# A change to a kernel

A Trainium2 kernel in raw Bass. Each change is traced through the code before it is run; then its result is given, and at the end why.

## The inputs

From the reference program:

~~~python
kernel_name = 'mk_gnn_ffn_d2_gnn_r8_5d7cdc'
~~~

The reference program's inputs, by name, type and shape:

~~~text
x: float32 [1250, 1024]
src: int32 [21250]
dst: int32 [21250]
L0_gnn_W_self0: float32 [1024, 1024]
L0_gnn_W_neigh0: float32 [1024, 1024]
L0_gnn_b0: float32 [1024]
L0_gnn_W_self1: float32 [1024, 1024]
L0_gnn_W_neigh1: float32 [1024, 1024]
L0_gnn_b1: float32 [1024]
L0_ffn_G1_R: float32 [1, 32, 4, 32]
L0_ffn_G2_R: float32 [4, 16, 1, 16]
L0_ffn_G1_I: float32 [1, 32, 4, 32]
L0_ffn_G2_I: float32 [4, 16, 1, 16]
L0_ffn_bias_real: float32 [512]
L0_ffn_bias_imag: float32 [512]
L1_gnn_W: float32 [1024, 1024]
L1_gnn_a: float32 [1, 2048]
L1_ffn_norm_weight: float32 [1024]
L1_ffn_router_weight: float32 [8, 1024]
L1_ffn_gate_up_weight: float32 [8, 704, 1024]
L1_ffn_down_weight: float32 [8, 1024, 352]
L1_ffn_residual_alpha: float32 []
~~~

## The kernel

This version passes the check below. Parts that the changes do not touch are left out, as marked.

~~~python
import numpy as np
import concourse.bass as bass
from concourse import mybir
from contextlib import ExitStack
F32 = mybir.dt.float32
F32R = mybir.dt.float32r
ALU = mybir.AluOpType
ACT = mybir.ActivationFunctionType
AX = mybir.AxisListType
N, P, D = 1250, 125, 1024
T, K, H = N // P, D // 128, D // 2
BASE = 16512
# ... lines 13 to 16 left out
WH_AT = RAW_AT + W_BYTES
WL_AT = WH_AT + W_BYTES
GH_AT = WL_AT + W_BYTES
GL_AT = GH_AT + G_BYTES
# ... lines 21 to 23 left out
HANDED_AT = CONST_AT - 5024
# ... lines 25 to 34 left out
class Consts:
# ... lines 36 to 44 left out
    def load_slice(self, eng, w, n):
        slot = n % self.SLOTS
        rows = w[n % K * 128:(n % K + 1) * 128, :]
# ... lines 48 to 56 stand in the diff
    def __init__(self, nc, const, ctx, weights, wh, wl, gh, gl, counts, scores):
        self.nc, self.const, self.weights = nc, const, weights
        self.wh, self.wl, self.gh, self.gl, self.scores = wh, wl, gh, gl, scores
# ... lines 60 to 63 left out
        local = Map(nc, RAW_AT, "dense")
# ... lines 65 to 68 left out
        self.x_own = local("x_own", [P, D])
# ... lines 70 to 72 left out
        local = Map(nc, self.unfold_at, "dense")
# ... lines 74 to 76 left out
        local = Map(nc, LOCAL_AT, "dense")
        self.counts = [counts, Map(nc, local.at, "dense")("counts", [P, T, P], F32R)]
# ... lines 79 to 88 left out
        local = Map(nc, GL_AT, "dense_ffn")
        local.at = GL_AT + G_BYTES - 6 * 4 * D
# ... lines 91 to 93 left out
        self.ffn_y = [local(f"y{u}", [P, D]) for u in range(2)]
    def load_slice(self, eng, n):
        self.const.load_slice(eng, self.weights[n // K], n)
class WeightSlices:
    def __init__(self, nc, d, name, index, before):
        sem = lambda s: nc.alloc_semaphore(f"{name}_{s}")
        self.d, self.index, self.before = d, index, before
        self.next_unfolded = index + 1 == d.UNFOLDED
        self.high, self.low, self.used = sem("w_high"), sem("w_low"), sem("w_used")
    def convert(self, act, k):
# ... lines 104 to 109 left out
        act.activation(d.wh[:, k, :], d.raw[:, n % d.SLOTS, :], ACT.Copy).then_inc(self.high, 1)
# ... lines 111 to 117 left out
    def split(self, dve, k):
        d, n = self.d, self.index * K + k
        dve.wait_ge(self.high, k + 1)
        dve.tensor_tensor(d.wl[:, k, :], d.raw[:, n % d.SLOTS, :], d.wh[:, k, :].bitcast(F32), ALU.subtract).then_inc(self.low, 1)
class Aggregate:
    def __init__(self, nc, d, name, index, before, xt_in, counts_by_src, counts_loaded, bias, residual, out):
        sem = lambda s: nc.alloc_semaphore(f"{name}_{s}")
        self.d, self.before, self.after = d, before, None
        if before is not None:
            before.after = self
        self.xt_in, self.counts_by_src, self.counts_loaded = xt_in, counts_by_src, counts_loaded
        self.bias, self.residual, self.out = bias, residual, out
# ... lines 130 to 132 left out
        self.x_loaded = sem("x_loaded")
# ... lines 134 to 138 left out
        self.mean_ready = sem("mean_ready")
# ... lines 140 to 153 stand in the diff
            u = (t + 1) % 2 if isinstance(t, int) else side
            if not first:
                if not isinstance(t, int) or t + 1 < T:
                    sp.wait_ge(self.agg_ready, 2 * t)
                    load_counts(sp, d.counts[u], self.counts_by_src, self.counts_loaded[u], t + 1)
# ... lines 159 to 166 left out
            if first:
                load_counts(sp, d.counts[1], self.counts_by_src, self.counts_loaded[1], 1)
            sp.dma_start(d.xt[1][:, :, :, :].bitcast(F32),
                         self.xt_in[bass.ds(t, 1), :, :, :, :].rearrange("o p a k n -> (o p) a k n")).then_inc(self.xt_loaded, 16)
            if self.residual is not None:
                if not first:
# ... lines 173 to 179 stand in the diff
        if self.before is None:
# ... lines 181 to 191 left out
    def gpsimd(self, pool):
# ... lines 193 to 197 left out
        def tile(t):
            for j in range(2):
# ... lines 200 to 206 stand in the diff
                    pool.tensor_tensor(d.mean[j][:, :], d.mean[j][:, :], d.x_own[:, cols], ALU.add).then_inc(self.mean_ready, 1)
# ... lines 208 to 214 left out
    def scalar(self, act):
# ... lines 216 to 223 left out
        def scale(t, u):
            act.wait_ge(self.y_ready, 2 * t)
            act.wait_ge(self.agg_ready, 2 * t + 2)
            for j in range(2):
                act.activation(d.mean[j][:, :], d.agg[u][j][0:P, :], ACT.Copy,
                               scale=d.dinv[:, bass.ds(t, 1)]).then_inc(self.mean_scaled, 1)
# ... lines 230 to 248 left out
    def add(self, dve, t, u):
        d = self.d
        for j in range(2):
# ... lines 252 to 258 stand in the diff
            self.w.split(dve, k)
        if self.before is not None:
            self.before.vector_tail(dve)
        self.w.split(dve, K - 1)
        if self.before is None:
# ... lines 264 to 270 left out
        self.add(dve, T - 1, 1)
# ... lines 272 to 278 stand in the diff
            for j in range(2):
                cols = slice(j * H, (j + 1) * H)
# ... lines 281 to 332 left out
class Project:
    def __init__(self, nc, d, name, index, before, rows, result, normalize=False, relu=False, xt_out=None,
                 bias=None, out=None, score_w=None, counts_ahead=None, unfold=None):
        sem = lambda s: nc.alloc_semaphore(f"{name}_{s}")
        self.d, self.before, self.after = d, before, None
        before.after = self
        self.rows, self.result, self.normalize, self.relu = rows, result, normalize, relu
# ... lines 340 to 342 left out
        self.x_loaded = [sem(f"x_loaded{u}") for u in range(2)]
# ... lines 344 to 364 left out
        if result == "residual":
            self.biased_ready = sem("biased_ready")
            self.y_ready = sem("y_ready")
            self.y_stored = [sem(f"y_stored{u}") for u in range(2)]
# ... lines 369 to 373 left out
    def xn_of(self, u):
# ... lines 375 to 381 stand in the diff
        eng.wait_ge(self.xt_low, T)
    def load(self, sp, t, u, pair):
# ... lines 384 to 390 left out
        else:
            sp.wait_ge(self.turned_ready, t - 1)
            if self.result == "residual":
# ... lines 394 to 400 stand in the diff
                     self.d.xt[u][:, :, :, :].bitcast(F32)).then_inc(self.xt_stored[u], 16)
    def sync(self, sp):
        def step(pair, u):
            self.load(sp, pair * 2 + (u + 2), u, pair + 1)
            if self.xt_out is not None:
# ... lines 406 to 434 left out
            pool.tensor_tensor(d.rstd[u][:, :], d.rstd[u][:, :], d.power[:, :], ALU.pow).then_inc(self.rstd_ready, 1)
# ... lines 436 to 442 stand in the diff
    def gpsimd(self, pool):
        if self.unfold is not None:
            self.unfold_all(pool)
        if self.result == "residual":
# ... lines 447 to 449 left out
        if self.normalize:
# ... lines 451 to 453 left out
            for u in range(2):
# ... lines 455 to 461 stand in the diff
# ... lines 462 to 466 left out
    def unfold_all(self, pool):
# ... lines 468 to 470 left out
        local = Map(self.d.nc, self.d.unfold_at, "unfold")
# ... lines 472 to 479 left out
        for part in range(2):
            pool.dma_start(first[:, part, :, :, :].rearrange("p k c b -> p k (c b)"),
                           train1[part].rearrange("(k p) n -> p k n", p=128)).then_inc(self.trains_loaded, 16)
            pool.dma_start(second[:, part, :, :].rearrange("p c e -> p (c e)"), train2[part]).then_inc(self.trains_loaded, 16)
# ... lines 484 to 487 left out
        with pool.Fori(0, KT) as k:
            done = [0]
            def then(ins):
                done[0] += 1
                ins.then_inc(self.unfold_step, 1)
                pool.wait_ge(self.unfold_step, steps * k + done[0])
# ... lines 494 to 506 left out
            for src, i, j in ((w_part[0], 0, 0), (w_part[0], 1, 1), (w_part[1], 0, 1), (minus, 1, 0)):
                pool.dma_start(w_out[bass.ds(k * 128 + i * H, 128), j * H:(j + 1) * H], src[:, :]).then_inc(self.unfold_stored, 16)
# ... lines 509 to 522 left out
    def result_high(self, act, t, u):
        d = self.d
        for j in range(2):
            if self.result == "residual":
                continue
            act.wait_ge(self.acc_ready, 2 * t + j + 1)
            act.activation(d.gh[0:P, bass.ds(t, 1), j * H:(j + 1) * H].rearrange("p o n -> p (o n)"),
                           d.own[u][j][0:P, :], ACT.Copy).then_inc(self.acc_high, 1)
# ... lines 531 to 537 stand in the diff
            self.before.scalar_scale_last(act)
# ... lines 539 to 544 left out
        self.turn_high(act, 1, 1, 0)
# ... lines 546 to 552 stand in the diff
                self.store_y(act, pair * 2 + u, u)
# ... lines 554 to 556 left out
        if self.after is None:
            self.scalar_tail(act)
    def scalar_tail(self, act):
        self.result_high(act, T - 1, 1)
# ... lines 561 to 567 stand in the diff
            dve.bn_stats(d.stats[u][:, 6 * j:6 * j + 6], d.x[u][:, j * H:(j + 1) * H]).then_inc(self.stats_ready, 1)
        dve.wait_ge(self.stats_ready, 2 * t + 2)
        dve.memset(d.waits[:, :], 0.0)
        dve.bn_aggr(d.moments[u][:, :], d.stats[u][:, :]).then_inc(self.moments_ready, 1)
    def apply(self, dve, t, u):
        d = self.d
        if not self.normalize:
            return
        dve.wait_ge(self.rstd_ready, t + 1)
        if self.result == "residual":
            if isinstance(t, int) and t == 0:
                dve.wait_ge(self.before.agg_ready, 2 * T)
            else:
                dve.wait_ge(self.turned_ready, t)
        dve.tensor_scalar(self.xn_of(u)[:, :], d.x[u][:, :], d.moments[u][:, 0:1], d.rstd[u][:, 0:1],
                          ALU.subtract, ALU.mult).then_inc(self.xn_ready, 1)
# ... lines 584 to 596 left out
    def result_of(self, dve, t, u, pair):
        d = self.d
        for j in range(2):
            cols = slice(j * H, (j + 1) * H)
            if self.result == "residual":
# ... lines 602 to 608 stand in the diff
                if self.result == "scores":
                    for c in range(2):
                        dve.wait_ge(self.scored, 4 * t)
                        dve.tensor_tensor_reduce(d.products[j][:, c, :], d.own[u][j][0:P, :], d.att_row[:, c, cols],
                                                 1.0, 0.0, ALU.mult, ALU.add,
# ... lines 614 to 616 left out
                dve.tensor_tensor(low, d.own[u][j][0:P, :], high.bitcast(F32), ALU.subtract).then_inc(self.acc_free, 1)
# ... lines 618 to 648 left out
    def turn(self, pe, t, u, pair):
        d = self.d
# ... lines 651 to 657 stand in the diff
            pe.wait_ge(self.xt_low, t)
        for k in range(K):
            ins = pe.transpose(d.turned[k // 4][:, k % 4, :], self.xn_of(u)[:, k * 128:(k + 1) * 128], d.ident)
            if k == K - 1:
                ins.then_inc(self.turned_ready, 1)
    def tensor(self, pe):
# ... lines 664 to 680 left out
        def products(t, u, j, first):
            if not first:
                pe.wait_ge(self.y_ready if self.result == "residual" else self.acc_free, 2 * t + j - 3)
# ... lines 684 to 688 left out
        def products_last():
            pe.wait_ge(self.y_ready if self.result == "residual" else self.acc_free, 2 * T - 4)
# ... lines 691 to 756 left out
CHUNKS = 168
STEP = 4
RING = 16
COLUMNS = CHUNKS + STEP
NONE = 2047
CLOSE = 8
WINDOW = 50
WINDOWS = N // WINDOW
WQ = WINDOW * T
WINDOW_SLOT = [0, 1, 0, 1, 2]
def count_project_phase(nc, name, const, edges_dst_chunks, edges_src_cols, edges_dst_cols, first_w, next_w, rows, xt_out,
# ... lines 768 to 773 left out
    with ExitStack() as ctx:
        ps = lambda s, shape: ctx.enter_context(nc.psum_tensor(f"{name}_{s}", shape, F32))
        local = Map(nc, RAW_AT, name)
        hot_row = local("hot_row", [128, RING, WQ], F16)
        hot_column = local("hot_column", [128, RING, P + 3], F16)
        local.at = max(local.at, RAW_AT + 4 * D * (const.SLOTS + 1))
        by_dst_last = Map(nc, local.at, name)("by_dst_last", [P, N])
        row_in = [local(f"row_in{i}", [128, COLUMNS]) for i in range(3)]
        iota = local("iota", [128, WQ], F16)
        base = local("base", [128, WINDOWS])
        row_no = local("row_no", [128, COLUMNS])
        column_no = local("column_no", [128, COLUMNS])
        bounds = local("bounds", [1, WINDOWS], I32)
# ... lines 787 to 794 left out
        by_dst = local("by_dst", [P, N])
        assert local.at <= WH_AT, local.at
        local = Map(nc, LOCAL_AT, name)
        xt = [local(f"xt{u}", [128, 2, K, P], F32R) for u in range(2)]
        by_src = [local(f"by_src{u}", [P, T, P], F32R) for u in range(2)]
# ... lines 800 to 803 left out
        local = Map(nc, GH_AT, name)
        iota_i = local("iota_i", [128, WQ], I32)
        base_i = local("base_i", [128, WINDOWS], I32)
        chunks_i = local("chunks_i", [CHUNKS // 2, 2, EDGE_TILE], I32)
# ... lines 808 to 816 stand in the diff
        below_last, after_first = local("below_last", [WINDOWS, CHUNKS]), local("after_first", [WINDOWS, CHUNKS])
        node_i = local("node_i", [WINDOWS, 2], I32)
        node = local("node", [WINDOWS, 2])
        begun, inside = local("begun", [WINDOWS, CHUNKS]), local("inside", [WINDOWS, CHUNKS])
        first_of, last_of = local("first_of", [WINDOWS, CHUNKS]), local("last_of", [WINDOWS, CHUNKS])
        first, after, last, packed = (local(s, [WINDOWS, 1]) for s in ("first", "after", "last", "packed"))
        assert local.at <= GH_AT + row_nine, local.at
        w_raw = Map(nc, GL_AT, name)("w_raw", [128, K, D])
        ident = const.ident
        counted = [ps(f"counted{b}", [128, 512]) for b in range(2)]
# ... lines 827 to 840 left out
        packed_up = sem("packed_up")
        bounds_ready = sem("bounds_ready")
        x_loaded = [sem(f"x_loaded{u}") for u in range(2)]
# ... lines 844 to 861 left out
        dst_stored = sem("dst_stored")
        src_stored = [sem(f"src_stored{u}") for u in range(2)]
        deg_ready = sem("deg_ready")
        deg_step = sem("deg_step")
        w_high = sem("w_high")
        w_low = sem("w_low")
        fixed = lambda t: isinstance(t, int)
# ... lines 869 to 877 left out
        def window_of(eng, v, q):
            w = eng.value_load(bounds[0:1, bass.ds(q * 5 + v, 1)], min_val=256, max_val=CHUNKS * 256 + CHUNKS - 1)
            return w & 255, w >> 8
        block = ctx.enter_context(nc.Block())
# ... lines 882 to 896 stand in the diff
                             xt[u][:, :, :, :].bitcast(F32)).then_inc(xt_stored[u], 16)
                if not fixed(t) or t + 2 < T:
                    sp.wait_ge(turned_ready, t + 1)
                    load_x(t + 2, u)
# ... lines 901 to 914 stand in the diff
        def _(pool):
            pool.iota(const.square[:, :], pattern=[[1, 128]], base=0, channel_multiplier=-1).then_inc(const_made, 1)
            pool.memset(const.power[:, :], -0.5).then_inc(const_made, 1)
            pool.memset(const.eps[:, :], 1e-5).then_inc(const_made, 1)
            pool.iota(below_last_i[:, :], pattern=[[1, 2], [2, CHUNKS // 2]], base=1 - CHUNKS, channel_multiplier=0).then_inc(made, 1)
            pool.iota(after_first_i[:, :], pattern=[[1, 2], [2, CHUNKS // 2]], base=1, channel_multiplier=0).then_inc(made, 1)
            pool.iota(node_i[:, :], pattern=[[WINDOW, 2]], base=0, channel_multiplier=WINDOW).then_inc(made, 1)
            pool.iota(iota_i[:, :], pattern=[[1, WQ]], base=0, channel_multiplier=0).then_inc(made, 1)
            pool.iota(base_i[:, :], pattern=[[WQ, WINDOWS]], base=0, channel_multiplier=0).then_inc(made, 1)
# ... lines 924 to 929 left out
            def degree(t, u):
# ... lines 931 to 933 left out
                pool.tensor_tensor(const.dinv[:, bass.ds(t, 1)], deg_two[u][:, :], deg_parts[u][:, 2:3], ALU.add).then_inc(deg_ready, 1)
# ... lines 935 to 944 left out
        def _(act):
            def turn(t, u, q):
                act.wait_ge(turned_ready, t + 1)
                if not (fixed(t) and t < 2):
                    act.wait_ge(acc_ready, 2 * t - 2)
                    act.wait_ge(xt_stored[u], 16 * q)
                for r in range(2):
                    act.activation(xt[u][:, 0, 4 * r:4 * r + 4, :], turned[r][:, :, :], ACT.Copy).then_inc(xt_high, 1)
            def evict(v, q):
# ... lines 954 to 960 stand in the diff
                    ins.then_inc(by_src_ready, 1)
            def round_of(t, u, q, r):
                k0, kn = ROUNDS[r]
# ... lines 964 to 970 stand in the diff
                               ACT.Copy, accum_out=deg_parts[u][:, r:r + 1]).then_inc(by_dst_ready, 1)
            def high(t, j):
                act.wait_ge(acc_ready, 2 * t + j + 1)
                act.activation(gh[0:P, bass.ds(t, 1), j * H:(j + 1) * H].rearrange("p o n -> p (o n)"),
# ... lines 975 to 1013 left out
            for i in range(W_PARTS):
                ks = slice(i * K // W_PARTS, (i + 1) * K // W_PARTS)
                act.dma_start(w_raw[:, ks, :], parts[:, ks, :]).then_inc(w_loaded[i], 16)
            for k in range(K):
# ... lines 1018 to 1021 left out
                act.activation(wh[:, k, :], w_raw[:, k, :], ACT.Copy).then_inc(w_high, 1)
            tiles(act, step)
        @block.vector
        def _(dve):
            n = [0]
            def then(ins, wait=True):
                n[0] += 1
                ins.then_inc(step_done, 1)
                if wait:
                    dve.wait_ge(step_done, n[0])
# ... lines 1032 to 1038 stand in the diff
                dve.memset(waits[:, :], 0.0)
                dve.bn_aggr(moments[u][:, :], stats[u][:, :]).then_inc(moments_ready, 1)
            def apply(t, u):
                dve.wait_ge(rstd_ready, t + 1)
                dve.tensor_scalar(x[u][:, :], x[u][:, :], moments[u][:, 0:1], rstd[u][:, 0:1],
                                  ALU.subtract, ALU.mult).then_inc(xn_ready, 1)
            def turn(t, u):
                for r in range(2):
                    dve.wait_ge(xt_high, 2 * t + r + 1)
                    ins = dve.tensor_tensor(xt[u][:, 1, 4 * r:4 * r + 4, :], turned[r][:, :, :],
                                            xt[u][:, 0, 4 * r:4 * r + 4, :].bitcast(F32), ALU.subtract)
                ins.then_inc(xt_low, 1)
            def low(t, j):
                dve.wait_ge(acc_high, 2 * t + j + 1)
                part = lambda g: g[0:P, bass.ds(t, 1), j * H:(j + 1) * H].rearrange("p o n -> p (o n)")
                dve.tensor_tensor(part(gl), acc[j][0:P, :], part(gh).bitcast(F32), ALU.subtract).then_inc(acc_free, 1)
            def rows_in(v, w):
                dve.tensor_scalar(row_in[WINDOW_SLOT[v]][:, :], row_no[:, :], base[:, bass.ds(w, 1)], None,
                                  ALU.subtract).then_inc(row_in_ready, 1)
            def hots(v, q):
# ... lines 1059 to 1062 left out
                with dve.Fori(begin, end, STEP) as c:
                    quarter = dve.snap(dve.snap(done) & (RING - STEP))
                    dve.wait_ge(hot_free, dve.snap(done) + STEP)
                    columns, rows = hot_column[:, bass.ds(quarter, STEP), :], hot_row[:, bass.ds(quarter, STEP), :]
                    of_column, of_row = column_no[:, bass.ds(c, STEP)], rows_of[:, bass.ds(c, STEP)]
                    for h in range(STEP):
                        dve.tensor_scalar(columns[:, h, 0:P], iota[:, 0:P], of_column[:, h:h + 1], None, ALU.is_equal)
                        dve.tensor_scalar(rows[:, h, :], iota[:, :], of_row[:, h:h + 1], None, ALU.is_equal).then_inc(hot_ready, 1)
# ... lines 1071 to 1073 left out
            def step(t, u, q):
# ... lines 1075 to 1091 left out
                low(t, 1)
# ... lines 1093 to 1098 stand in the diff
            dve.wait_ge(chunks_loaded, 16)
# ... lines 1100 to 1104 left out
            then(dve.tensor_copy(after_first[:, :], after_first_i[:, :]), False)
# ... lines 1106 to 1111 stand in the diff
            then(dve.tensor_scalar(begun[:, :], least_row[:, :], node[:, 1:2], None, ALU.is_lt))
            then(dve.scalar_tensor_tensor(inside[:, :], most_row[:, :], node[:, 0:1], begun[:, :], ALU.is_ge, ALU.mult))
            then(dve.tensor_tensor(first_of[:, :], below_last[:, :], inside[:, :], ALU.mult), False)
            then(dve.tensor_tensor(last_of[:, :], after_first[:, :], inside[:, :], ALU.mult))
            then(dve.tensor_reduce(first[:, :], first_of[:, :], AX.X, ALU.min), False)
            then(dve.tensor_reduce(last[:, :], last_of[:, :], AX.X, ALU.max))
            then(dve.tensor_scalar(first[:, :], first[:, :], float(CHUNKS - 1), None, ALU.add))
            then(dve.tensor_scalar(after[:, :], first[:, :], 1.0, None, ALU.add))
# ... lines 1120 to 1149 stand in the diff
            hots(0, 0)
# ... lines 1151 to 1156 left out
        def _(pe):
            pe.wait_ge(consts, 2)
            pe.sem_inc(hot_free, RING)
            done = pe.alloc_register(f"{name}_hot_used")
            pe.reg_mov(done, 0)
            def turn(t, u):
                pe.wait_ge(xn_ready, t + 1)
                pe.wait_ge(xt_low, t)
                for k in range(K):
                    ins = pe.transpose(turned[k // 4][:, k % 4, :], x[u][:, k * 128:(k + 1) * 128], ident[0:P, 0:P])
                ins.then_inc(turned_ready, 1)
            def count(v, q):
# ... lines 1169 to 1173 left out
                with pe.Fori(begin, end, STEP):
                    quarter = pe.snap(pe.snap(done) & (RING - STEP))
                    columns, rows = hot_column[:, bass.ds(quarter, STEP), :], hot_row[:, bass.ds(quarter, STEP), :]
                    pe.wait_ge(hot_ready, pe.snap(done) + STEP)
# ... lines 1178 to 1249 left out
            pe.matmul(counted[1][0:1, 0:WINDOWS], packed[:, :], ident[0:WINDOWS, 0:WINDOWS], start=True, stop=True).then_inc(packed_up, 1)
            turn(0, 0)
            pe.wait_ge(bounds_ready, 1)
            tiles(pe, step)
    def stored_rows(eng):
        for u in range(2):
# ... lines 1256 to 1263 stand in the diff
    EXPERTS = 8
# ... lines 1265 to 1268 left out
    with ExitStack() as ctx:
        ps = lambda s, shape: ctx.enter_context(nc.psum_tensor(f"{name}_{s}", shape, F32))
        local = Map(nc, RAW_AT, name)
        counts = [local(f"counts{u}", [P, T, P]) for u in range(2)]
# ... lines 1273 to 1283 left out
        local = Map(nc, LOCAL_AT, name)
        token = [local(f"token{u}", [P, D]) for u in range(2)]
# ... lines 1286 to 1310 left out
        counts_loaded = [sem(f"counts_loaded{u}") for u in range(2)]
        x_loaded = [sem(f"x_loaded{u}") for u in range(2)]
# ... lines 1313 to 1338 left out
        base_stored = [sem(f"base_stored{u}") for u in range(2)]
        token_stored = [sem(f"token_stored{u}") for u in range(2)]
# ... lines 1341 to 1348 left out
        fixed = lambda t: isinstance(t, int)
        block = ctx.enter_context(nc.Block())
        @block.sync
        def _(sp):
# ... lines 1353 to 1364 stand in the diff
                    load_counts(t + 3, 1 - u)
                if not (fixed(t) and t == 0):
                    finish(t - 1, 1 - u, q + u - 1)
# ... lines 1368 to 1376 stand in the diff
                load_x(t, t)
            sp.wait_ge(weight_ready, 1)
            load_counts(2, 0)
# ... lines 1380 to 1387 stand in the diff
        @block.gpsimd
        def _(pool):
            pool.iota(square[:, :], pattern=[[1, P]], base=0, channel_multiplier=-1).then_inc(made, 1)
# ... lines 1391 to 1403 left out
            def step(t, u, q):
                done = [0]
                def then(ins):
                    done[0] += 1
                    ins.then_inc(pool_step, 1)
                    pool.wait_ge(pool_step, 8 * t + done[0])
# ... lines 1410 to 1430 left out
        def _(act):
# ... lines 1432 to 1443 left out
            def turn(t):
                act.wait_ge(turned_ready, t + 1)
                act.wait_ge(logit_ready, t)
                for r in range(2):
                    ins = act.activation(token_t[:, 4 * r:4 * r + 4, :], turned[r], ACT.Copy)
                ins.then_inc(token_t_ready, 1)
# ... lines 1450 to 1502 left out
        def _(dve):
# ... lines 1504 to 1506 left out
            def edge_leaky(t, u):
                dve.wait_ge(z_ready, t + 1)
                dve.wait_ge(weight_ready, t)
# ... lines 1510 to 1516 stand in the diff
                dve.wait_ge(ph_ready, t + 1)
                dve.tensor_tensor(pl[u][:, :, :], weight[:, :, :], ph[u][:, :, :].bitcast(F32), ALU.subtract).then_inc(pl_ready, 1)
            def step(t, u, q):
# ... lines 1520 to 1525 left out
# ... lines 1526 to 1532 stand in the diff
# ... lines 1533 to 1537 left out
                dve.memset(waits[:, :], 0.0)
# ... lines 1539 to 1545 stand in the diff
                if ahead:
# ... lines 1547 to 1554 left out
        def _(pe):
# ... lines 1556 to 1576 left out
            def turn(t, u):
                pe.wait_ge(token_ready, t + 1)
                pe.wait_ge(token_t_ready, t)
                pe.wait_ge(logit_read, t)
                for k in range(K):
                    ins = pe.transpose(turned[k // 4][:, k % 4, :], token[u][:, k * 128:(k + 1) * 128], ident[:, :])
                ins.then_inc(turned_ready, 1)
# ... lines 1584 to 1638 left out
def route_phase(nc, name, buffers, logits, alpha, gate_up_t, down_t):
    sem = lambda s: nc.alloc_semaphore(f"{name}_{s}")
    E = EXPERTS
    with ExitStack() as ctx:
        ps = lambda s, shape: ctx.enter_context(nc.psum_tensor(f"{name}_{s}", shape, F32))
        local = Map(nc, buffers.place.at, name)
# ... lines 1645 to 1710 left out
        w_high = sem("w_high")
# ... lines 1712 to 1767 left out
            def then(ins, wait=True):
                n[0] += 1
                ins.then_inc(step, 1)
                if wait:
                    dve.wait_ge(step, n[0])
# ... lines 1773 to 1858 left out
def expert_phase(nc, name, buffers, tokens, gate_up_t, down_t, out):
    sem = lambda s: nc.alloc_semaphore(f"{name}_{s}")
    E, KU, W2 = EXPERTS, K, 2 * HID
    with ExitStack() as ctx:
        ps = lambda s, shape: ctx.enter_context(nc.psum_tensor(f"{name}_{s}", shape, F32))
        local = buffers.place
# ... lines 1865 to 1888 left out
        w_high = sem("w_high")
# ... lines 1890 to 1952 left out
        def _(act):
            def split(e, side, p):
                ups, downs = PIECES[p]
                act.wait_ge(raw_loaded[p], 16 * PIECE_LOADS[p] * e)
                if ups:
                    ins = act.activation(up_w[:, side, 0, slice(*ups), :], up_raw[:, slice(*ups), :], ACT.Copy)
                for d in downs:
                    ins = act.activation(down_w[:, side, 0, d, :], down_raw[:, d, :], ACT.Copy)
                ins.then_inc(w_high, 1)
# ... lines 1962 to 2011 left out
        def _(dve):
            def split(e, side, p):
                ups, downs = PIECES[p]
                dve.wait_ge(w_high, 4 * e + (p - 3))
                if ups:
                    ks = slice(*ups)
                    ins = dve.tensor_tensor(up_w[:, side, 1, ks, :], up_raw[:, ks, :], up_w[:, side, 0, ks, :].bitcast(F32), ALU.subtract)
                for d in downs:
                    ins = dve.tensor_tensor(down_w[:, side, 1, d, :], down_raw[:, d, :], down_w[:, side, 0, d, :].bitcast(F32), ALU.subtract)
                ins.then_inc(w_ready, 1)
# ... lines 2022 to 2068 left out
        def _(pe):
            def turn_x(i):
                pe.wait_ge(gathered, 16 * i + 16)
                def turn(side):
                    for k in range(K):
                        ins = pe.transpose(turned[k // 4][:, k % 4, :], x[:, side, k * 128:(k + 1) * 128], ident[:, :])
                    ins.then_inc(x_turned, 1)
# ... lines 2076 to 2121 left out
def gnn_ffn_gnn_moe_kernel(nc, x, edges_src_cols, edges_dst_cols, edges_dst_chunks, w_self0, w_neigh0, bias0,
                           w_self1, w_neigh1, bias1, train1, train2, ffn_bias, att_w, att_a, norm_w, router_t,
                           gate_up_t, down_t, alpha, out):
    dram = lambda name, shape, dt=F32: nc.dram_tensor(name, shape, dt, kind="Internal").ap()
    counts_by_src = dram("counts_by_src", [T, P, T, P])
    counts_by_dst = dram("counts_by_dst", [T, P, T, P])
# ... lines 2128 to 2133 left out
    tokens = dram("tokens", [N, D])
    logits = dram("logits", [P, T, EXPERTS])
    place = lambda name, shape, dt, at: nc.alloc_sbuf_tensor_at(name, shape, dt, offset=BASE + at)
    wh = place("wh", [128, K, D], F32R, WH_AT)
    wl = place("wl", [128, K, D], F32R, WL_AT)
    gh = place("gh", [128, T, DG], F32R, GH_AT)
    gl = place("gl", [128, T, DG], F32R, GL_AT)
    counts = place("counts", [P, T, P], F32R, HANDED_AT)
    scores = place("scores", [P, T, 2], F32, HANDED_AT)
    counts_loaded = [[nc.alloc_semaphore(f"counts_loaded{i}{u}") for u in range(2)] for i in range(2)]
# ... lines 2144 to 2146 left out
    before = nc.snapshot_sems()
# ... lines 2148 to 2154 left out
    before = nc.snapshot_sems()
# ... lines 2156 to 2163 left out
def _layout(inputs):
    a = {k: np.asarray(v) for k, v in inputs.items()}
    pad = np.full(COLUMNS * EDGE_TILE - a["src"].shape[0], NONE, a["src"].dtype)
    src = np.concatenate([a["src"], pad])
    dst = np.concatenate([a["dst"], pad])
# ... lines 2169 to 2199 left out
~~~

## The check

Each version is built for the chip and then run in the instruction-level simulator with its race detector on. The run must end, and the outputs must be finite and agree with the reference within bounds. A version can fail by a data race, a semaphore race, a deadlock, NaN or inf, wrong values, a read of memory that it has not written, or a refusal by the build. The simulator fills memory that was never written with NaN and refuses most reads of bytes that still belong to an earlier tile.

## Change 1, to the kernel above

~~~diff
--- before.py
+++ after.py
@@ -48,9 +48,12 @@
         eng.dma_start(self.raw[:, slot, :], rows).then_inc(self.raw_loaded[slot], 16)
 def node_rows(x, t):
     return x[bass.ds(t * P, P), :]
+LANDED = 32
+def move_rows(eng, to, rows, landed):
+    for part in (slice(0, 112), slice(112, P)):
+        eng.dma_start(to[part], rows[part]).then_inc(landed, 16)
 def load_counts(eng, counts, counts_by_src, done, t):
-    eng.dma_start(counts[:, :, :].bitcast(F32),
-                  counts_by_src[bass.ds(t, 1), :, :, :].rearrange("o s k d -> (o s) k d")).then_inc(done, 16)
+    move_rows(eng, counts[:, :, :].bitcast(F32), counts_by_src[bass.ds(t, 1), :, :, :].rearrange("o s k d -> (o s) k d"), done)
 class Dense:
     SLOTS = Consts.SLOTS
     UNFOLDED = 3
@@ -140,14 +143,14 @@
         self.y_ready = sem("y_ready")
         self.y_stored = sem("y_stored")
     def out_stored(self, eng, t):
-        eng.wait_ge(self.y_stored, 16 * (t + 1))
+        eng.wait_ge(self.y_stored, LANDED * (t + 1))
     def banks_free(self, eng, u):
         eng.wait_ge(self.y_ready, 2 * (T - 1 + u))
     def turned_free(self, eng):
         eng.wait_ge(self.mean_scaled, 2 * (T - 1))
     def store(self, sp, t):
         sp.wait_ge(self.y_ready, 2 * t + 2)
-        sp.dma_start(node_rows(self.out, t), self.d.y[:, :]).then_inc(self.y_stored, 16)
+        move_rows(sp, node_rows(self.out, t), self.d.y[:, :], self.y_stored)
     def sync(self, sp):
         d = self.d
         def loads_of(t, first, side=None):
@@ -173,7 +176,7 @@
                     sp.wait_ge(self.mean_ready, 2 * t)
                 else:
                     sp.wait_ge(self.before.unfold_stored, 64 * (H // 128))
-                sp.dma_start(d.x_own[:, :], node_rows(self.residual, t)).then_inc(self.x_loaded, 16)
+                move_rows(sp, d.x_own[:, :], node_rows(self.residual, t), self.x_loaded)
         store = lambda t: self.store(sp, t)
         loads_of(0, True)
         loads_of(1, False)
@@ -200,7 +203,7 @@
                 cols = slice(j * H, (j + 1) * H)
                 if self.residual is not None:
                     if j == 0:
-                        pool.wait_ge(self.x_loaded, 16 * t + 16)
+                        pool.wait_ge(self.x_loaded, LANDED * t + LANDED)
                         pool.tensor_tensor(d.x_own[:, :], d.x_own[:, :], d.bias_row[:, :], ALU.add).then_inc(self.x_biased, 1)
                         pool.wait_ge(self.x_biased, t + 1)
                     pool.wait_ge(self.mean_scaled, 2 * t + j + 1)
@@ -252,7 +255,7 @@
             dve.wait_ge(self.mean_ready, 2 * t + j + 1)
             if j == 0:
                 dve.wait_ge(self.own_ready, 2 * t + 2)
-                dve.wait_ge(self.y_stored, 16 * t)
+                dve.wait_ge(self.y_stored, LANDED * t)
             dve.tensor_tensor(d.y[:, j * H:(j + 1) * H], d.own[u][j][0:P, :], d.mean[j][:, :], ALU.add).then_inc(self.y_ready, 1)
     def vector(self, dve):
         for k in range(K - 1):
@@ -272,7 +275,7 @@
     def tensor(self, pe):
         d = self.d
         def neighbours(t, u, first, pair=None):
-            pe.wait_ge(self.counts_loaded[u], 16 * (t // 2 if pair is None else pair) + 16)
+            pe.wait_ge(self.counts_loaded[u], LANDED * (t // 2 if pair is None else pair) + LANDED)
             ahead = first and u == 0 and self.before is not None
             if ahead:
                 pe.wait_ge(self.before.acc_free, 2 * T - 2)
@@ -375,7 +378,7 @@
         return self.d.xn if self.result == "residual" else self.d.x[u]
     def out_stored(self, eng, t):
         u, pair = (t % 2, t // 2) if isinstance(t, int) else t
-        eng.wait_ge(self.y_stored[u], 16 * pair + 16)
+        eng.wait_ge(self.y_stored[u], LANDED * pair + LANDED)
     def banks_free(self, eng, u):
         eng.wait_ge(self.y_ready, 2 * (T - 1 + u))
     def turned_free(self, eng):
@@ -394,7 +397,7 @@
                 sp.wait_ge(self.biased_ready, t - 1)
             if isinstance(self.before, Project):
                 self.before.out_stored(sp, (u, pair))
-        sp.dma_start(self.d.x[u][:, :], node_rows(self.rows, t)).then_inc(self.x_loaded[u], 16)
+        move_rows(sp, self.d.x[u][:, :], node_rows(self.rows, t), self.x_loaded[u])
     def store_xt(self, sp, t, u):
         sp.wait_ge(self.xt_low, t + 1)
         sp.dma_start(self.xt_out[bass.ds(t, 1), :, :, :, :].rearrange("o p a k n -> (o p) a k n"),
@@ -436,7 +439,7 @@
     def bias_of(self, pool, t, u, pair):
         d = self.d
         if self.result == "residual":
-            pool.wait_ge(self.x_loaded[u], pair * 16 + 16)
+            pool.wait_ge(self.x_loaded[u], pair * LANDED + LANDED)
             if not (isinstance(pair, int) and pair == 0):
                 pool.wait_ge(self.y_ready, 2 * t - 2)
             pool.tensor_tensor(d.biased[u][:, :], d.x[u][:, :], d.ffn_bias[:, :], ALU.add).then_inc(self.biased_ready, 1)
@@ -455,7 +458,7 @@
                 self.rstd_of(pool, 2 + u, u)
                 self.bias_of(pool, 2 + u, u, 1)
             if self.after is not None:
-                pool.wait_ge(self.before.y_stored, 16 * T)
+                pool.wait_ge(self.before.y_stored, LANDED * T)
                 pool.dma_start(self.d.att_row[:, :, :].rearrange("p c n -> p (c n)"),
                                self.after.score_w.broadcast_to([P, 2 * D])).then_inc(self.after.extra, 16)
             with pool.Fori(2, T // 2) as pair:
@@ -531,7 +534,7 @@
     def store_y(self, act, t, u):
         if self.result == "residual":
             act.wait_ge(self.y_ready, 2 * t + 2)
-            act.dma_start(node_rows(self.out, t), self.d.ffn_y[u][:, :]).then_inc(self.y_stored[u], 16)
+            move_rows(act, node_rows(self.out, t), self.d.ffn_y[u][:, :], self.y_stored[u])
     def scalar(self, act):
         d = self.d
         if isinstance(self.before, Aggregate):
@@ -546,7 +549,7 @@
         self.w.refill(act, K - 1)
         if self.result == "scores":
             for u in range(2):
-                act.wait_ge(self.before.y_stored[u], 16 * (T // 2))
+                act.wait_ge(self.before.y_stored[u], LANDED * (T // 2))
         self.result_high(act, 0, 0)
         with act.Fori(0, T // 2 - 1) as pair:
             for u in range(2):
@@ -561,7 +564,7 @@
         self.store_y(act, T - 1, 1)
     def stats_of(self, dve, t, u, pair):
         d = self.d
-        dve.wait_ge(self.x_loaded[u], 16 * (pair + 1))
+        dve.wait_ge(self.x_loaded[u], LANDED * (pair + 1))
         if not self.normalize:
             return
         for j in range(2):
@@ -602,7 +605,7 @@
                 dve.wait_ge(self.acc_ready, 2 * t + j + 1)
                 if j == 0:
                     dve.wait_ge(self.biased_ready, t + 1)
-                    dve.wait_ge(self.y_stored[u], 16 * pair)
+                    dve.wait_ge(self.y_stored[u], LANDED * pair)
                 dve.tensor_tensor(d.ffn_y[u][:, cols], d.own[u][j][0:P, :], d.biased[u][:, cols], ALU.add).then_inc(self.y_ready, 1)
             else:
                 dve.wait_ge(self.acc_high, 2 * t + j + 1)
@@ -651,7 +654,7 @@
         if self.normalize:
             pe.wait_ge(self.xn_ready, t + 1)
         else:
-            pe.wait_ge(self.x_loaded[u], 16 * (pair + 1))
+            pe.wait_ge(self.x_loaded[u], LANDED * (pair + 1))
         if isinstance(t, int) and t == 0:
             self.before.turned_free(pe)
         else:
@@ -808,9 +811,6 @@
         src_i = local("src_i", [128, COLUMNS], I32)
         dst_i = local("dst_i", [128, COLUMNS], I32)
         chunks_f = local("chunks_f", [CHUNKS // 2, 2, EDGE_TILE])
-        src = local("src", [128, COLUMNS])
-        dst = local("dst", [128, COLUMNS])
-        tile_no = [local(f"tile_no{i}", [128, COLUMNS]) for i in range(2)]
         least, most = local("least", [CHUNKS // 2, 2]), local("most", [CHUNKS // 2, 2])
         least_row, most_row = local("least_row", [WINDOWS, CHUNKS]), local("most_row", [WINDOWS, CHUNKS])
         below_last_i, after_first_i = local("below_last_i", [WINDOWS, CHUNKS], I32), local("after_first_i", [WINDOWS, CHUNKS], I32)
@@ -882,15 +882,15 @@
         @block.sync
         def _(sp):
             def load_x(t, u):
-                sp.dma_start(x[u][:, :], node_rows(rows, t)).then_inc(x_loaded[u], 16)
+                move_rows(sp, x[u][:, :], node_rows(rows, t), x_loaded[u])
             def store_by_src(t, u, q):
                 sp.wait_ge(by_src_ready, parts_done(u, q))
-                sp.dma_start(counts_by_src[bass.ds(t, 1), :, :, :].rearrange("o s k d -> (o s) k d"),
-                             by_src[u][:, :, :].bitcast(F32)).then_inc(src_stored[u], 16)
+                move_rows(sp, counts_by_src[bass.ds(t, 1), :, :, :].rearrange("o s k d -> (o s) k d"),
+                          by_src[u][:, :, :].bitcast(F32), src_stored[u])
             def store_by_dst(t):
                 sp.wait_ge(by_dst_ready, 3 * t + 3)
-                sp.dma_start(counts_by_dst[:, :, bass.ds(t, 1), :].rearrange("t d o s -> d (t o) s"),
-                             (by_dst_last if fixed(t) and t == T - 1 else by_dst)[:, :].rearrange("d (t s) -> d t s", s=P)).then_inc(dst_stored, 16)
+                move_rows(sp, counts_by_dst[:, :, bass.ds(t, 1), :].rearrange("t d o s -> d (t o) s"),
+                          (by_dst_last if fixed(t) and t == T - 1 else by_dst)[:, :].rearrange("d (t s) -> d t s", s=P), dst_stored)
             def step(t, u, q):
                 sp.wait_ge(xt_low, t + 1)
                 sp.dma_start(xt_out[bass.ds(t, 1), :, :, :, :].rearrange("o p a k n -> (o p) a k n"),
@@ -901,14 +901,14 @@
                 if not (fixed(t) and t == 0):
                     store_by_dst(t - 1)
                 if fixed(t) and t == T - 1:
-                    sp.wait_ge(src_stored[0], 16 * (T // 2 - 1))
+                    sp.wait_ge(src_stored[0], LANDED * (T // 2 - 1))
                     load_counts(sp, *counts_ahead, 0)
                 store_by_src(t, u, q)
             sp.dma_start(chunks_i[:, :, :], edges_dst_chunks).then_inc(chunks_loaded, 16)
+            load_x(0, 0)
             sp.dma_start(src_i[:, :], edges_src_cols).then_inc(cols_loaded, 16)
             sp.dma_start(dst_i[:, :], edges_dst_cols).then_inc(cols_loaded, 16)
-            for t in range(2):
-                load_x(t, t)
+            load_x(1, 1)
             tiles(sp, step)
             store_by_dst(T - 1)
         @block.gpsimd
@@ -954,7 +954,7 @@
                 act.wait_ge(counted_ready, q * 5 + (v + 1))
                 for n, (u, d0, at, dn) in enumerate(PARTS[v]):
                     if (v, n) in ((0, 0), (2, 1)) and not (fixed(q) and q == 0):
-                        act.wait_ge(src_stored[u], 16 * q)
+                        act.wait_ge(src_stored[u], LANDED * q)
                         act.wait_ge(round_ready, 6 * q - (3 if u == 0 else 0))
                     ins = act.activation(by_src[u][:, :, d0:d0 + dn],
                                          counted[v % 2][0:P, at * T:(at + dn) * T].rearrange("b (d a) -> b a d", a=T), ACT.Copy)
@@ -964,7 +964,7 @@
                 act.wait_ge(round_ready, 3 * t + r + 1)
                 last = fixed(t) and t == T - 1
                 if r == 0 and not last and not (fixed(t) and t == 0):
-                    act.wait_ge(dst_stored, 16 * t)
+                    act.wait_ge(dst_stored, LANDED * t)
                 if r == 0 and not (fixed(t) and t < 2):
                     act.wait_ge(deg_ready, t - 1)
                 act.activation((by_dst_last if last else by_dst)[:, k0 * P:(k0 + kn) * P], count_turned[(u + r) % 2][0:P, 0:kn * P],
@@ -1032,7 +1032,7 @@
             done = dve.alloc_register(f"{name}_hot_made")
             dve.reg_mov(done, 0)
             def stats_of(t, u, q):
-                dve.wait_ge(x_loaded[u], 16 * (q + 1))
+                dve.wait_ge(x_loaded[u], LANDED * (q + 1))
                 for j in range(2):
                     dve.bn_stats(stats[u][:, 6 * j:6 * j + 6], x[u][:, j * H:(j + 1) * H]).then_inc(stats_ready, 1)
                 dve.wait_ge(stats_ready, 2 * t + 2)
@@ -1093,6 +1093,9 @@
                 if ahead:
                     apply(t + 2, u)
             need = lambda count: dve.wait_ge(step_done, count)
+            def split(k):
+                dve.wait_ge(w_high, k + 1)
+                dve.tensor_tensor(wl[:, k, :], w_raw[:, k, :], wh[:, k, :].bitcast(F32), ALU.subtract).then_inc(w_low, 1)
             dve.wait_ge(const_made, 1)
             dve.tensor_scalar(ident[:, :], const.square[:, :], 0.0, None, ALU.is_equal).then_inc(consts, 1)
             dve.memset(zeros[:, :], 0.0).then_inc(consts, 1)
@@ -1106,6 +1109,7 @@
             then(dve.tensor_copy(node[:, :], node_i[:, :]), False)
             then(dve.tensor_copy(iota[:, :], iota_i[:, :]), False)
             then(dve.tensor_copy(base[:, :], base_i[:, :]), False)
+            stats_of(0, 0, 0)
             dve.wait_ge(ends_up, 4)
             then(dve.tensor_copy(least_row[:, :], count_turned[0][0:WINDOWS, 0:CHUNKS]), False)
             then(dve.tensor_copy(most_row[:, :], count_turned[1][0:WINDOWS, 0:CHUNKS]))
@@ -1120,30 +1124,29 @@
             then(dve.tensor_tensor(last[:, :], last[:, :], after[:, :], ALU.max))
             dve.scalar_tensor_tensor(packed[:, :], last[:, :], 256.0, first[:, :], ALU.mult, ALU.add).then_inc(packed_ready, 1)
             dve.wait_ge(cols_loaded, 32)
-            then(dve.tensor_copy(src[:, :], src_i[:, :]), False)
-            then(dve.tensor_copy(dst[:, :], dst_i[:, :]))
-            then(dve.tensor_scalar(tile_no[1][:, :], src[:, :], float(P), None, ALU.is_ge))
-            for k in range(2, T):
-                then(dve.scalar_tensor_tensor(tile_no[k % 2][:, :], src[:, :], float(k * P), tile_no[1 - k % 2][:, :], ALU.is_ge, ALU.add))
-            last_tile = tile_no[(T - 1) % 2]
-            then(dve.scalar_tensor_tensor(column_no[:, :], last_tile[:, :], -float(P), src[:, :], ALU.mult, ALU.add), False)
-            then(dve.scalar_tensor_tensor(row_no[:, :], dst[:, :], float(T), last_tile[:, :], ALU.mult, ALU.add), False)
-            def split(k):
-                dve.wait_ge(w_high, k + 1)
-                dve.tensor_tensor(wl[:, k, :], w_raw[:, k, :], wh[:, k, :].bitcast(F32), ALU.subtract).then_inc(w_low, 1)
-            stats_of(0, 0, 0)
+            then(dve.tensor_copy(column_no[:, :], src_i[:, :]), False)
+            then(dve.tensor_copy(row_no[:, :], dst_i[:, :]))
+            apply(0, 0)
             dve.wait_ge(packed_up, 1)
             dve.tensor_copy(bounds[:, :], counted[1][0:1, 0:WINDOWS]).then_inc(bounds_ready, 1)
             split(0)
             split(1)
-            apply(0, 0)
-            stats_of(1, 1, 0)
+            turn(0, 0)
             split(2)
             split(3)
-            turn(0, 0)
+            stats_of(1, 1, 0)
+            split(4)
+            split(5)
             apply(1, 1)
-            for k in range(4, K):
-                split(k)
+            split(6)
+            split(7)
+            tile_no = row_in[1:3]
+            then(dve.tensor_scalar(tile_no[1][:, :], column_no[:, :], float(P), None, ALU.is_ge))
+            for k in range(2, T):
+                then(dve.scalar_tensor_tensor(tile_no[k % 2][:, :], column_no[:, :], float(k * P), tile_no[1 - k % 2][:, :], ALU.is_ge, ALU.add))
+            last_tile = tile_no[(T - 1) % 2]
+            then(dve.scalar_tensor_tensor(column_no[:, :], last_tile[:, :], -float(P), column_no[:, :], ALU.mult, ALU.add), False)
+            then(dve.scalar_tensor_tensor(row_no[:, :], row_no[:, :], float(T), last_tile[:, :], ALU.mult, ALU.add), False)
             need(n[0])
             dve.wait_ge(bounds_ready, 1)
             rows_in(0, 0)
@@ -1256,8 +1259,8 @@
             eng.wait_ge(xt_stored[u], 16 * (T // 2))
     def stored_counts(eng):
         for u in range(2):
-            eng.wait_ge(src_stored[u], 16 * (T // 2))
-        eng.wait_ge(dst_stored, 16 * T)
+            eng.wait_ge(src_stored[u], LANDED * (T // 2))
+        eng.wait_ge(dst_stored, LANDED * T)
     return stored_rows, stored_counts
 def attention_phase(nc, name, rows, counts_by_dst, scores, norm_w, router_t, gh, gl, base, tokens, logits):
     sem = lambda s: nc.alloc_semaphore(f"{name}_{s}")
@@ -1353,12 +1356,12 @@
             sp.dma_start(nw_row[:, :], norm_w.broadcast_to([P, D])).then_inc(once, 16)
             sp.dma_start(router[:, :, :], router_t.rearrange("p (k e) -> p k e", e=EXPERTS)).then_inc(once, 16)
             def load_counts(t, u):
-                sp.dma_start(counts[u][:, :, :], counts_by_dst[bass.ds(t, 1), :, :, :].rearrange("o d k s -> (o d) k s")).then_inc(counts_loaded[u], 16)
+                move_rows(sp, counts[u][:, :, :], counts_by_dst[bass.ds(t, 1), :, :, :].rearrange("o d k s -> (o d) k s"), counts_loaded[u])
             def load_x(t, u):
-                sp.dma_start(x[u][:, :], node_rows(rows, t)).then_inc(x_loaded[u], 16)
+                move_rows(sp, x[u][:, :], node_rows(rows, t), x_loaded[u])
             def store_token(t, u):
                 sp.wait_ge(token_ready, t + 1)
-                sp.dma_start(node_rows(tokens, t), token[u][:, :]).then_inc(token_stored[u], 16)
+                move_rows(sp, node_rows(tokens, t), token[u][:, :], token_stored[u])
             def step(t, u, q):
                 if not fixed(t) or t + 3 < T:
                     sp.wait_ge(weight_ready, t + 2)
@@ -1368,9 +1371,9 @@
             def finish(t, u, q):
                 store_token(t, u)
                 sp.wait_ge(base_ready, t + 1)
-                sp.dma_start(node_rows(base, t), x[u][:, :]).then_inc(base_stored[u], 16)
+                move_rows(sp, node_rows(base, t), x[u][:, :], base_stored[u])
                 if not fixed(t) or t + 2 < T:
-                    sp.wait_ge(base_stored[u], 16 * q + 16)
+                    sp.wait_ge(base_stored[u], LANDED * q + LANDED)
                     load_x(t + 2, u)
             for t in range(2):
                 load_counts(t, t)
@@ -1380,8 +1383,8 @@
             tiles(sp, step)
             finish(T - 1, 1, T // 2 - 1)
             for u in range(2):
-                sp.wait_ge(token_stored[u], 16 * (T // 2))
-                sp.wait_ge(base_stored[u], 16 * (T // 2))
+                sp.wait_ge(token_stored[u], LANDED * (T // 2))
+                sp.wait_ge(base_stored[u], LANDED * (T // 2))
             sp.wait_ge(logit_read, T)
             sp.dma_start(logits, logit_rows[:, :, :]).then_inc(once, 16)
             sp.wait_ge(once, 48)
@@ -1510,7 +1513,7 @@
                 dve.scalar_tensor_tensor(e[:, :, :], z[u][:, :, :], 0.1, z[u][:, :, :], ALU.mult, ALU.max).then_inc(leaky_ready, 1)
             def edge_weight(t, u, q):
                 dve.wait_ge(e_ready, t + 1)
-                dve.wait_ge(counts_loaded[u], 16 * q + 16)
+                dve.wait_ge(counts_loaded[u], LANDED * q + LANDED)
                 dve.wait_ge(pl_ready, t)
                 dve.scalar_tensor_tensor(weight[:, :, :], e[:, :, :], LARGEST, counts[u][:, :, :], ALU.min, ALU.mult).then_inc(weight_ready, 1)
             def edge_low(t, u):
@@ -1526,7 +1529,7 @@
                 dve.reciprocal(rtotal[u][:, :], total[u][:, :]).then_inc(rtotal_ready, 1)
                 if ahead:
                     edge_weight(t + 2, u, q + 1)
-                dve.wait_ge(x_loaded[u], 16 * q + 16)
+                dve.wait_ge(x_loaded[u], LANDED * q + LANDED)
                 dve.wait_ge(exp_ready, t + 1)
                 dve.scalar_tensor_tensor(x[u][:, :], low[:, :], -1.0, x[u][:, :], ALU.add, ALU.add).then_inc(elu_ready, 1)
                 dve.wait_ge(elu_ready, t + 1)
@@ -1539,7 +1542,7 @@
                 dve.bn_aggr(moments[u][:, :], stats[u][:, :]).then_inc(moments_ready, 1)
                 dve.wait_ge(moments_ready, t + 1)
                 if not (fixed(t) and t < 2):
-                    dve.wait_ge(token_stored[u], 16 * q)
+                    dve.wait_ge(token_stored[u], LANDED * q)
                     dve.wait_ge(turned_ready, t - 1)
                 dve.scalar_tensor_tensor(token[u][:, :], x[u][:, :], moments[u][:, 0:1], nw_row[:, :],
                                          ALU.subtract, ALU.mult).then_inc(centred_ready, 1)
~~~

### Trace

1. The diff, in order.
- `LANDED = 32` and `move_rows`: rows 0–111 and rows 112–124 move in two DMAs, each adding 16 to `landed`. `load_counts` now uses it.
- Aggregate: `y_stored`, `x_loaded` and `counts_loaded[u]` go to units of 32, for the `y` store and the `x_own` load.
- Project: `x_loaded[u]` and `y_stored[u]` go to 32, in SP loads, ACT stores and the pool, DVE, PE and ACT waits.
- Count phase: `src`, `dst` and `tile_no` leave the GH scratch. `x_loaded`, `src_stored` and `dst_stored` go to 32. `load_x(0, 0)` is issued before the edge columns.
- DVE prologue: `stats_of(0,0,0)`, `apply(0,0)` and `turn(0,0)` move earlier, the splits interleave, and the tile numbering runs last, in `row_in[1:3]` and in place on `column_no` and `row_no`.
- `stored_counts` and the attention phase: `counts_loaded`, `x_loaded`, `token_stored` and `base_stored` go to 32.

2. Does `move_rows` cover the rows exactly? P = 125, so the slices hold 112 and 13 rows, disjoint and complete. Both sides are sliced on the leading dim: `to[part]` on `node_rows(...)` is [125, 1024], and on the rearranged counts [125, 10, 125]. For `by_dst` the DRAM pattern is `d (t o) s` and the SBUF one `d t s`, both led by d = 125. Partition 112 as a start is an ordinary DMA address. Steps over partitions stay in dim 0, as the Trainium skill's DMA page requires.

3. Can a wait pass while one half is still moving? Each DMA gives exactly 16, so with one pair of DMAs in flight per semaphore, 32 is reached only when both are complete. The DMA page warns of partial increments from later transfers, so each semaphore needs its overlap checked.
- Aggregate `y_stored`: DVE waits `LANDED * t` before writing `d.y` for t, and the store waits `y_ready` at 2t+2. At t = 0 it waits 0, at t = 5 it waits 160, at t = 9 it waits 288. Store t starts only after DVE passed that wait, so only one pair is outstanding.
- Aggregate `x_loaded`: the load of t waits `mean_ready` at 2t, which follows the pool's wait of 32(t-1)+32. One pair.
- Project `y_stored[u]`: DVE waits `LANDED * pair` before `ffn_y[u]` is rewritten. Pair 0 gives 0, pair 4 gives 128, and the final ACT wait is 32*5 = 160 for five stores per side.

4. Count phase `src_stored[u]`: ACT waits `LANDED * q` before refilling `by_src[u]`, so store q+1 starts after store q landed. Before the handed load SP waits `LANDED * (T // 2 - 1)` = 128 on side 0, the stores of tiles 0, 2, 4 and 6. At t = 9, side 0 has also issued tile 8. Can its increments fill the 128? Tile 8's store follows `by_src_ready`, whose evictions waited 32*4 = 128 first, so they cannot substitute for an earlier store. `load_counts(..., 0)` reads tile 0, which is down by then.

5. `dst_stored`: for t from 1 to 8 ACT waits 32t, so store t-1 is complete before `by_dst` is rewritten. For t = 9 the data goes to `by_dst_last` without a wait, so the stores of 8 and 9 may overlap. The only later wait is `LANDED * T` = 320, the full total, which no partial count can satisfy.

6. `counts_loaded[u]` in the Aggregate: side 0's first load comes through `counts_ahead`, also by `load_counts`, hence 32. PE waits 32*pair+32, and the next load of a side waits `agg_ready`, after PE consumed the old one. Attention: DVE waits 32q+32, and `load_counts(t + 3, 1 - u)` waits `weight_ready` at t+2, so the previous load was consumed.

7. Attention rows: `finish` stores `x[u]`, waits `base_stored[u]` at 32q+32, then reloads. At q = 0 that is 32, at q = 3 it is 128, and the end waits 160 for five stores. `token_stored[u]` at 32q protects `token[u]`: when q = 1 it needs 32, the whole first store. Both close.

8. Is a consumer of a converted semaphore still at 16? Every printed wait on these names is in LANDED. `xt_loaded`, `xt_stored`, `cols_loaded`, `once` and `chunks_loaded` keep plain DMAs and 16. Waits in omitted lines are not visible, and nothing is concluded from them.

9. Moved statistics: `stats_of(0,0,0)` waits `x_loaded[0]` at 32. SP issues `load_x(0, 0)` second, with no wait before it. It adds 2 to `stats_ready` and 1 to `moments_ready`. Later `stats_of(1,1,0)` waits 4, and gets it. The `then(..., False)` copies before it are not lost: the next waiting `then`, after `most_row`, waits for all of `n[0]`, before `node` is read.

10. Could `apply(0,0)` before `packed_up` deadlock? It waits `rstd_ready` 1, from pool, which needs moments already produced. The PE matmul for `packed_up` needs `packed_ready`, incremented earlier on DVE. PE then runs `turn(0, 0)` with `xn_ready` 1 and `xt_low` 0. `bounds` reads `counted[1]` while PE may write `turned`; these are different PSUM tensors, and `counted` fills a whole bank.

11. Now `turn(0,0)` after `split(1)`: it needs `xt_high` 1 and 2 from ACT's turn, which needs `turned_ready` 1. ACT's weight conversions print no wait and fill `w_high`; if ACT turns only after all eight, DVE merely waits, because no ACT wait printed for the conversions or for that turn needs a split. The exact ACT placement is left out. `apply(1,1)` needs `rstd_ready` 2, which follows `stats_of(1,1,0)` above it. PE's next turn needs `xt_low` 1, already given. `split` is now defined before its first use.

12. Tile numbering. `column_no` gets `src_i` and `row_no` gets `dst_i`; the second `then` waits both. `tile_no[1]` is `row_in[2]`, `tile_no[0]` is `row_in[1]`, both [128, 172] F32. k = 2 writes `row_in[1]` from `row_in[2]`; k = 9 writes `row_in[2]` from `row_in[1]`. Each step waits. `last_tile = tile_no[9 % 2]` is `row_in[2]`, so its value is the count of thresholds passed.

13. Does the in-place update spoil an input? All comparisons of `column_no` finish before it becomes src - 125*tile. `row_no` then becomes 10*dst + tile and reads only itself and `last_tile`, so the missing wait between the two is harmless. Each output element replaces its own input. A pad of 2047 gives 2047 - 1125 = 922, still matching no column.

14. Does `row_in` hold live data then? Its first user is `rows_in(0, 0)` on slot 0, after `need(n[0])`. Slots 1 and 2 are written later on the same DVE. `by_dst_last` overlays them but is written only at t = 9. Ahead-loaded raw slices stop below `RAW_AT + 4 * D * (const.SLOTS + 1)`, where `row_in` starts or later.

15. Early splits let PE and ACT reach `high(0, 0)`, writing `gh`, while numbering still runs. Does numbering read GH scratch? Its inputs are now `column_no`, `row_no` and `row_in`, all in the RAW map. The last scratch reads, of `src_i` and `dst_i`, precede `split(0)`, so `w_low` orders them before any tile 0 product. Removing four tiles only shrinks the GH map below its assert.

16. Weighing: no printed line fails. The riskiest new access is numbering in `row_in[1:3]` with in-place `column_no` after the splits; it is closed by the waiting `then` chain and `need(n[0])`. The residual risk is an omitted wait still in units of 16, or an omitted ACT or pool order. The forecast is that the version passes.

Verdict before the run: it passes the check (chance of passing: 85 in 100).

### Result

The version passed the check. It also gave the right result on a Trainium2 chip.

## Why change 1 passed

A near version failed with a data race:

~~~text
RaceCondition: Single-core race (core 0)
WRITE(gh_51) without proper synchronization with prior op READ(neigh0_src_i_94) which is DVE instruction #44, but this WRITE is only synchronized with DVE instructions through #43.
Prior Instruction I-724 : DVE TensorCopy wait:S[neigh0_cols_loaded]>=32 out=[dt.float32@neigh0_src_97_set:[[172, 128], [1, 172]]] in=[dt.int32@neigh0_src_i_94_set:[[172, 128], [1, 172]]]  update:S[neigh0_step_done]++1
Current Instruction I-409 : ACT Activation wait:S[neigh0_acc_ready]>=2 out=[dt.float32r@gh_51_set+512:[[10260, 125], [1, 512]]] in=[dt.float32@neigh0_acc1_set:[[512, 125], [1, 512]], 0, 1, 0] func=ActivationFunctionType.Copy  update:S[neigh0_acc_high]++1
~~~

From that version to this one (the hunks that bear on the fault; one other is left out):

~~~diff
--- before.py
+++ after.py
@@ -812,7 +812,4 @@
         dst_i = local("dst_i", [128, COLUMNS], I32)
         chunks_f = local("chunks_f", [CHUNKS // 2, 2, EDGE_TILE])
-        src = local("src", [128, COLUMNS])
-        dst = local("dst", [128, COLUMNS])
-        tile_no = [local(f"tile_no{i}", [128, COLUMNS]) for i in range(2)]
         least, most = local("least", [CHUNKS // 2, 2]), local("most", [CHUNKS // 2, 2])
         least_row, most_row = local("least_row", [WINDOWS, CHUNKS]), local("most_row", [WINDOWS, CHUNKS])
@@ -1127,4 +1124,7 @@
             then(dve.tensor_tensor(last[:, :], last[:, :], after[:, :], ALU.max))
             dve.scalar_tensor_tensor(packed[:, :], last[:, :], 256.0, first[:, :], ALU.mult, ALU.add).then_inc(packed_ready, 1)
+            dve.wait_ge(cols_loaded, 32)
+            then(dve.tensor_copy(column_no[:, :], src_i[:, :]), False)
+            then(dve.tensor_copy(row_no[:, :], dst_i[:, :]))
             apply(0, 0)
             dve.wait_ge(packed_up, 1)
@@ -1132,20 +1132,20 @@
             split(0)
             split(1)
-            stats_of(1, 1, 0)
             turn(0, 0)
             split(2)
             split(3)
+            stats_of(1, 1, 0)
+            split(4)
+            split(5)
             apply(1, 1)
-            for k in range(4, K):
-                split(k)
-            dve.wait_ge(cols_loaded, 32)
-            then(dve.tensor_copy(src[:, :], src_i[:, :]), False)
-            then(dve.tensor_copy(dst[:, :], dst_i[:, :]))
-            then(dve.tensor_scalar(tile_no[1][:, :], src[:, :], float(P), None, ALU.is_ge))
+            split(6)
+            split(7)
+            tile_no = row_in[1:3]
+            then(dve.tensor_scalar(tile_no[1][:, :], column_no[:, :], float(P), None, ALU.is_ge))
             for k in range(2, T):
-                then(dve.scalar_tensor_tensor(tile_no[k % 2][:, :], src[:, :], float(k * P), tile_no[1 - k % 2][:, :], ALU.is_ge, ALU.add))
+                then(dve.scalar_tensor_tensor(tile_no[k % 2][:, :], column_no[:, :], float(k * P), tile_no[1 - k % 2][:, :], ALU.is_ge, ALU.add))
             last_tile = tile_no[(T - 1) % 2]
-            then(dve.scalar_tensor_tensor(column_no[:, :], last_tile[:, :], -float(P), src[:, :], ALU.mult, ALU.add), False)
-            then(dve.scalar_tensor_tensor(row_no[:, :], dst[:, :], float(T), last_tile[:, :], ALU.mult, ALU.add), False)
+            then(dve.scalar_tensor_tensor(column_no[:, :], last_tile[:, :], -float(P), column_no[:, :], ALU.mult, ALU.add), False)
+            then(dve.scalar_tensor_tensor(row_no[:, :], row_no[:, :], float(T), last_tile[:, :], ALU.mult, ALU.add), False)
             need(n[0])
             dve.wait_ge(bounds_ready, 1)
~~~

The easiest place to break is GH scratch. `src_i` and `dst_i` share bytes with `gh`, which ACT fills in `high` during tile 0. Here `dve.wait_ge(cols_loaded, 32)` and the copies into `column_no` and `row_no` come before `split(0)`, and the second `then` waits for both. All later numbering uses `column_no`, `row_no` and `row_in[1:3]`, outside that region.

In the near version `src_i` was copied only after `split(k)` up to K - 1. Its message names that copy, DVE instruction #44 (I-724), against the ACT write of `gh` (I-409), ordered with DVE only through #43. Likely #43 is the last split: ACT waits `acc_ready`, PE raises that after products needing the low weights, and `w_low` shows nothing after the last split. PE's `w_low` wait is left out. Near-version `src`, `dst` and `tile_no` also lay in GH scratch, after `chunks_f`. Whether moving the copies alone would have left the numbering exposed is not shown: the message names only `src_i`, and that variant is not run.

The deciding rule comes from the message and code: a scratch read must precede the last increment through which the overwriting engine is ordered. This version passed the check and was right on the chip.

The trace in hindsight. The forecast was right. Step 15 decided it: it asked whether numbering still reads GH scratch while ACT writes `gh`, and closed that by the copies' place before `split(0)`; step 12 supplies the new homes of the tiles. Step 15 rests on PE's left-out wait on `w_low`, and step 11 on left-out ACT placement. The result settles both doubts for the check, as well as the doubt in steps 8 and 16 about an omitted wait still in units of 16: none made this version fail.

To carry over. When a change moves prologue work past the increments that release a later phase, list every scratch buffer that work reads or writes, and check that the last access to bytes the later phase overwrites comes before the last such increment.
